# A change to a kernel

A Trainium2 kernel in Tile. Each change is traced through the code before it is run; then its result is given, and at the end why.

## The inputs

From the reference program:

~~~python
kernel_name = 'mk_rec_standalone_d1_rec_eca47e'
def setup_inputs(seed: int = 0):
    np.random.seed(seed)
    _w = jnp.asarray
    def _rec_inputs():
        import jax
        import jax.numpy as jnp
        _rk = jax.random.key(seed)
        r_x = -0.000520686 + 1.00062 * jax.random.normal(jax.random.fold_in(_rk, 1), (4096, 32, 16), jnp.float32)
        return r_x
    r_x = _rec_inputs()
    def _L0_rec_setup():
        import jax, jax.numpy as jnp
        import numpy as np
        EPS = 1e-05
        ROWS, FIELDS, EMB = (4096, 32, 16)
        def _batchnorm(h, gamma, beta):
            mean = jnp.mean(h, axis=(0, 2), keepdims=True)
            var = jnp.var(h, axis=(0, 2), keepdims=True)
            return (h - mean) * jax.lax.rsqrt(var + EPS) * gamma[None, :, None] + beta[None, :, None]
        def _cin_layer(out, x, W, b, gamma, beta):
            r, _, e = x.shape
            h = jnp.einsum('rne,rfe->rnfe', out, x).reshape(r, -1, e)
            h = jnp.einsum('rce,oc->roe', h, W) + b[None, :, None]
            return _batchnorm(h, gamma, beta)
        key = jax.random.key(seed)
        k = jax.random.split(key, 5)
        x = jax.random.normal(k[0], (ROWS, FIELDS, EMB), dtype=jnp.float32)
        W1 = jax.random.normal(k[1], (128, 1024), dtype=jnp.float32) * (1.0 / np.sqrt(1024))
        b1 = jax.random.normal(k[2], (128,), dtype=jnp.float32) * 0.01
        W2 = jax.random.normal(k[3], (128, 2048), dtype=jnp.float32) * (1.0 / np.sqrt(2048))
        b2 = jax.random.normal(k[4], (128,), dtype=jnp.float32) * 0.01
        g1 = jnp.ones((128,), jnp.float32)
        beta1 = jnp.zeros((128,), jnp.float32)
        g2 = jnp.ones((128,), jnp.float32)
        beta2 = jnp.zeros((128,), jnp.float32)
        return {'x': x, 'W1': W1, 'b1': b1, 'g1': g1, 'beta1': beta1, 'W2': W2, 'b2': b2, 'g2': g2, 'beta2': beta2}
    _L0_rec_all = _L0_rec_setup()
    _L0_rec_in = {k: v for k, v in _L0_rec_all.items() if k in ('W1', 'b1', 'g1', 'beta1', 'W2', 'b2', 'g2', 'beta2', )}
    del _L0_rec_all
    return {
        "r_x": r_x,
        "L0_rec_W1": _L0_rec_in["W1"],
        "L0_rec_b1": _L0_rec_in["b1"],
        "L0_rec_g1": _L0_rec_in["g1"],
        "L0_rec_beta1": _L0_rec_in["beta1"],
        "L0_rec_W2": _L0_rec_in["W2"],
        "L0_rec_b2": _L0_rec_in["b2"],
        "L0_rec_g2": _L0_rec_in["g2"],
        "L0_rec_beta2": _L0_rec_in["beta2"],
    }
~~~

## The kernel

This version passes the check below.

~~~python
from contextlib import ExitStack, nullcontext
import concourse.bass as bass
import concourse.tile as tile
from concourse import mybir
from concourse._compat import with_exitstack
FP = mybir.dt.float32
AF = mybir.ActivationFunctionType
ALU = mybir.AluOpType
AX = mybir.AxisListType
P = 128
ROWS, FIELDS, EMB = 4096, 32, 16
SITES = ROWS * EMB
HALF = SITES // 2
T = 512
NC = HALF // T
NT = 2 * NC
RT = T // EMB
KEEP = 64
EPS = 1e-5
WRAP = 48
GROUP = 8
SG = 20
LAST = 4
STAGES = (3, 0, 1, 2)
DIFF = 16
BEGIN = 6
ENDING = 4
@with_exitstack
def tile_cin(ctx: ExitStack, tc: tile.TileContext, xa, xb, xr, w1, w1m, w2, bn, out):
    nc = tc.nc
    const = ctx.enter_context(tc.tile_pool(name="const", bufs=1))
    dram = ctx.enter_context(tc.tile_pool(name="dram", bufs=1, space=bass.MemoryType.DRAM))
    sums = ctx.enter_context(tc.tile_pool(name="sums", bufs=1))
    spool = ctx.enter_context(tc.tile_pool(name="spool", bufs=2))
    epool = ctx.enter_context(tc.tile_pool(name="epool", bufs=2))
    xpool = ctx.enter_context(tc.tile_pool(name="xpool", bufs=1))
    bpool = ctx.enter_context(tc.tile_pool(name="bpool", bufs=2))
    apool = ctx.enter_context(tc.tile_pool(name="apool", bufs=6))
    psum = ctx.enter_context(tc.tile_pool(name="psum", bufs=6, space=bass.MemoryType.PSUM))
    factors = ctx.enter_context(tc.tile_pool(name="factors", bufs=2, space=bass.MemoryType.PSUM))
    low, high = slice(0, KEEP), slice(KEEP, P)
    def load_bn():
        bn_sb = const.tile([P, 6], FP, tag="bn", name="bn_sb")
        nc.scalar.dma_start(bn_sb, bn)
        return bn_sb
    eps = const.tile([P, 1], FP, tag="eps", name="eps")
    nc.vector.memset(eps, EPS)
    nc.scalar.activation(const.tile([P, 1], FP, tag="sd", name="table"), eps, AF.Sqrt)
    class Stats:
        def __init__(self, name, tiles, more):
            self.name = name
            full, rest = divmod(tiles - LAST, SG)
            self.sizes = [SG] * full + [rest] * (rest > 0) + [LAST]
            n = len(self.sizes)
            self.groups = const.tile([P, n + more, 3], FP, tag=f"groups{name}", name=f"groups{name}")
            self.more = self.groups[:, n:]
            for g, size in enumerate(self.sizes):
                nc.vector.memset(self.groups[:, g, 0:1], float(size * T))
            self.group = self.at = 0
        def add(self, h):
            if self.at == 0:
                self.stats = spool.tile([P, SG, 6], FP, tag=f"stats{self.name}", name=f"stats{self.name}")
            nc.vector.bn_stats(self.stats[:, self.at, :], h)
            self.at += 1
            if self.at == self.sizes[self.group]:
                group = self.groups[:, self.group]
                nc.vector.bn_aggr(group[:, 1:3], self.stats[:, : self.at].rearrange("p a b -> p (a b)"))
                nc.vector.tensor_scalar(group[:, 2:3], group[:, 2:3], float(self.at * T), None, ALU.mult)
                self.at = 0
                self.group += 1
    class ScaleShift:
        def __init__(self, ss, rows, groups, gamma, beta, factor=1.0):
            self.groups = groups.rearrange("p a b -> p (a b)")[rows]
            self.gamma, self.beta, self.factor, self.ss = gamma[rows], beta[rows], factor, ss[rows]
            mv = const.tile([P, 2], FP, tag="mv", name="mv")
            columns = (const.tile([P, 1], FP, tag=tag, name=tag) for tag in ("sd", "ve", "mean", "r", "c", "rg"))
            self.mv = mv[rows]
            self.sd, self.half_ve, self.mean, self.r, self.c, self.rg = (column[rows] for column in columns)
            self.eps = eps[rows]
        def moments(self):
            return nc.vector.bn_aggr(self.mv, self.groups)
        def root(self):
            return nc.scalar.activation(self.sd, self.mv[:, 1:2], AF.Sqrt, bias=self.eps)
        def negatives(self):
            nc.vector.tensor_scalar(self.half_ve, self.mv[:, 1:2], EPS, -0.5, ALU.add, ALU.mult)
            return nc.vector.tensor_scalar(self.mean, self.mv[:, 0:1], -self.factor, None, ALU.mult)
        def inverse(self):
            nc.vector.reciprocal(self.r, self.sd)
            return nc.vector.tensor_scalar(self.c, self.r, self.r, self.half_ve, ALU.mult, ALU.mult)
        def scaled(self):
            return nc.scalar.activation(self.rg, self.r, AF.Identity, scale=self.gamma)
        def results(self):
            nc.vector.tensor_scalar(self.ss[:, 0:1], self.c, 1.5, self.rg, ALU.add, ALU.mult)
            return nc.vector.tensor_scalar(self.ss[:, 1:2], self.mean, self.ss[:, 0:1], self.beta, ALU.mult, ALU.add)
        def all(self):
            for step in (self.moments, self.root, self.negatives, self.inverse, self.scaled, self.results):
                step()
    def load_a(c, i):
        a = apool.tile([P, 2 * T], FP, tag="a", name="a")
        nc.sync.dma_start(a, hs[c][16 * i : 16 * (i + 1), :].unsqueeze(1).to_broadcast([16, 8, 2 * T]))
        return a
    def load_b(c):
        b = bpool.tile([P, 4, T], FP, tag="b", name="b")
        at = xb.offset + 2 * c * WRAP * T
        nc.sync.dma_start(b, bass.AP(xb.tensor, at, [[0, 16], [4 * T, 8], [1, 4 * T]]))
        return b
    def load_bx(c):
        bx = bpool.tile([P, 4, T], FP, tag="bx", name="bx")
        at = xb.offset + ((2 * c + 1) * WRAP + 2) * T
        nc.sync.dma_start(bx[:, 2:4], bass.AP(xb.tensor, at, [[0, 16], [4 * T, 8], [1, 2 * T]]))
        d = diffs[c // DIFF][c % DIFF * 8 : (c % DIFF + 1) * 8, :]
        to = bx[:, 0:2].rearrange("p q t -> p (q t)")
        nc.sync.dma_start(to, d.unsqueeze(0).to_broadcast([16, 8, 2 * T]))
        return bx
    xs = xpool.tile([P, 2, 2 * T], FP, tag="x", name="xs")
    xd = xpool.tile([P, 2 * T], FP, tag="xd", name="xd")
    def load_x(g, k):
        at = xb.offset + ((2 * DIFF * g + 1) * WRAP + 2 * k) * T
        nc.sync.dma_start(xs[:, k], bass.AP(xb.tensor, at, [[2 * WRAP * T, DIFF], [4 * T, 8], [1, 2 * T]]))
    def negate(part):
        x = xs[:, 0, part * T : (part + 1) * T]
        return nc.scalar.activation(x, x, AF.Identity, scale=-1.0)
    def difference(part):
        to = slice(part * T // 2, (part + 1) * T // 2)
        return nc.vector.tensor_reduce(xd[:, to], xs[:, :, to].rearrange("p k t -> p t k"), AX.X, ALU.add)
    def store_difference(g):
        return nc.scalar.dma_start(diffs[g], xd)
    EARLY = [(12, lambda: load_x(0, 1)), (16, lambda: load_x(0, 0)), (41, lambda: store_difference(0))]
    EARLY += [(30 + 2 * k, lambda k=k: negate(k)) for k in range(2)]
    EARLY += [(34 + 2 * k, lambda k=k: difference(k)) for k in range(4)]
    EARLY += [(72, lambda: load_b(0)), (80, lambda: load_bx(0))]
    EARLY += [(88 + 8 * k, lambda i=i: load_a(0, i)) for k, i in enumerate(STAGES)]
    early = []
    loads = []
    def loaded(c):
        if c == 0:
            b, bx, *a = early[-6:]
        else:
            with tc.issue_after(loads[-1].ins):
                b, bx = load_b(c), load_bx(c)
                a = [load_a(c, i) for i in STAGES]
        return dict(zip(STAGES, a)), b, bx
    lasts = {}
    def queue(engine, make):
        with tc.issue_after(lasts[engine].ins) if engine in lasts else nullcontext():
            lasts[engine] = make()
        return lasts[engine]
    ones = epool.tile([P, T], FP, tag="ed", name="ones")
    nc.vector.memset(ones, 1.0)
    begun = factors.tile([P, T], FP, tag="f", name="begun")
    for _ in range(BEGIN):
        nc.tensor.matmul(begun, ones[:, :P], ones, start=True, stop=True)
    select = bpool.tile([KEEP, 4, 16, 8], FP, tag="b", name="select")
    nc.gpsimd.memset(select, 1.0)
    nc.gpsimd.affine_select(
        out=select,
        in_=select,
        pattern=[[-16, 4], [-1, 16], [0, 8]],
        compare_op=ALU.is_equal,
        fill=0.0,
        base=0,
        channel_multiplier=1,
    )
    spread = const.tile([KEEP, P], FP, tag="spread", name="spread")
    block = const.tile([KEEP, 4], FP, tag="block", name="block")
    hs = [dram.tile([KEEP, 2 * T], FP, tag=f"h{c}", name=f"h{c}") for c in range(NC)]
    diffs = [dram.tile([P, 2 * T], FP, tag=f"x{g}", name=f"x{g}") for g in range(NC // DIFF)]
    d1 = sums.tile([P, ROWS // 2], FP, tag="sum", name="d1")
    stats1 = Stats(1, NT - ENDING, 2 * ENDING)
    ss1 = const.tile([P, 2], FP, tag="ss1", name="ss1")
    with ExitStack() as one:
        lpool = one.enter_context(tc.tile_pool(name="lpool", bufs=4))
        rpool = one.enter_context(tc.tile_pool(name="rpool", bufs=1))
        opool = one.enter_context(tc.tile_pool(name="opool", bufs=2))
        kpool = one.enter_context(tc.tile_pool(name="kpool", bufs=3))
        zpool = one.enter_context(tc.tile_pool(name="zpool", bufs=4))
        wpool = one.enter_context(tc.tile_pool(name="wpool", bufs=1))
        def load_rem(g):
            r = rpool.tile([P, 2 * T], FP, tag="r", name="r")
            with tc.issue_after(loads[-1].ins) if loads else nullcontext():
                nc.sync.dma_start(r, bass.AP(xr.tensor, xr.offset + g * P * 2 * T, [[2 * T, P], [1, 2 * T]]))
            return r
        def load_main(t):
            a = lpool.tile([P, 2 * T], FP, tag="a", name="a")
            nc.sync.dma_start(
                a, bass.AP(xa.tensor, xa.offset + t * FIELDS * 2 * T, [[2 * T, FIELDS], [0, 4], [1, 2 * T]])
            )
            b = lpool.tile([P, 2 * T], FP, tag="b", name="b")
            at_b = bass.AP(xb.tensor, xb.offset + (t * WRAP + 2) * T, [[T, FIELDS], [4 * T, 4], [1, 2 * T]])
            loads.append(nc.sync.dma_start(b, at_b))
            return a, b
        w1_sb = wpool.tile([P, 6, P], FP, tag="w1", name="w1_sb")
        nc.scalar.dma_start(w1_sb, w1)
        w1m_sb = zpool.tile([P, 6, P], FP, tag="z", name="w1m_sb")
        nc.scalar.dma_start(w1m_sb, w1m)
        bn_sb = load_bn()
        w2_sb = const.tile([P, 16, P], FP, tag="w2", name="w2_sb")
        s_sb = const.tile([P, 4, 4, 2, KEEP], FP, tag="s", name="s_sb")
        neg_sb = const.tile([P, 2, 2, KEEP], FP, tag="neg", name="neg_sb")
        b1, g1, beta1, b2, g2, beta2 = (bn_sb[:, k : k + 1] for k in range(6))
        nc.gpsimd.tensor_tensor(w1_sb, w1_sb, w1m_sb, ALU.add)
        def combine_weights():
            w = w2_sb.rearrange("p (i j) o -> p i j o", j=4)
            a11, a21, a12, a22 = (w[:, :, j : j + 2, m] for j in (0, 2) for m in (low, high))
            s1, s2, s3, s4 = (s_sb[:, k] for k in range(4))
            minus = []
            for q in range(2):
                minus.append((neg_sb[:, q, 0], a21[:, STAGES[0], q], a11[:, STAGES[0], q], ALU.subtract))
                nc.vector.tensor_scalar(neg_sb[:, q, 1], a21[:, STAGES[0], q], -1.0, None, ALU.mult)
            for to, x, y, op in (
                (s1, a21, a22, ALU.add),
                (s2, s1, a11, ALU.subtract),
                (s3, a11, a21, ALU.subtract),
                (s4, a12, s2, ALU.subtract),
                *minus,
            ):
                nc.vector.tensor_tensor(to, x, y, op)
        pss = {}
        eds = {}
        late_evictions = []
        kept = {}
        def finish(t):
            c, half = divmod(t, 2)
            ps = pss.pop(t)
            to = slice(half * KEEP, (half + 1) * KEEP)
            if half == 0:
                eds[c] = epool.tile([P, T], FP, tag="ed", name="ed")
                kept[c] = kpool.tile([KEEP, 2 * T], FP, tag="h", name="kept")
            ed = eds[c]
            e = opool.tile([P, T], FP, tag="e", name="e")
            nc.scalar.activation(e, ps, AF.Identity, bias=b1)
            stats1.add(e)
            h = kept[c]
            nc.scalar.activation(h[:, half * T : (half + 1) * T], ps[:KEEP, :], AF.Identity, bias=b1[:KEEP])
            if half == 1:
                nc.scalar.dma_start(hs[c], kept.pop(c))
            done = nc.scalar.activation(ed[to, :], ps[KEEP:, :], AF.Identity, bias=b1[KEEP:])
            if half == 1:
                sum_direct(c)
            return done
        def sum_direct(c):
            return nc.vector.tensor_reduce(
                d1[:, c * RT : (c + 1) * RT],
                eds.pop(c).rearrange("p (r e) -> p r e", e=EMB),
                AX.X,
                ALU.add,
            )
        def leftovers(r):
            zr = rpool.tile([P, T], FP, tag="zr", name="zr")
            nc.vector.tensor_tensor(zr, r[:, :T], r[:, T:], ALU.mult)
            return zr
        def add_leftovers(t, zr):
            for k in range(4):
                rows = slice(32 * k, 32 * (k + 1))
                ended = t == k == 0
                nc.tensor.matmul(
                    pss[t + k], w1_sb[rows, 4 + t % GROUP // 4, :], zr[rows, :], start=not ended, stop=ended
                )
        def multiply_main(z, a, b, k):
            n = k.stop - k.start
            return nc.vector.tensor_tensor(
                z[:, k],
                a.rearrange("p (a t) -> p a t", a=2)[:, k].unsqueeze(2).to_broadcast([P, n, 2, T]),
                b.rearrange("p (b t) -> p b t", b=2).unsqueeze(1).to_broadcast([P, n, 2, T]),
                ALU.mult,
            )
        ending = NT - ENDING
        main = [load_main(0)]
        r = load_rem(0)
        for t in range(NT - ENDING):
            s = t % GROUP
            if s == 4 and t + 4 < NT:
                r = load_rem(t // GROUP + 1)
            if t + 1 < NT:
                main.append(load_main(t + 1))
            if s == 0 and t > 0:
                zr = leftovers(r)
            z = zpool.tile([P, 2, 2, T], FP, tag="z", name="z")
            for k in (slice(0, 1), slice(1, 2)) if t == 0 else (slice(0, 2),):
                product = multiply_main(z, *main[0], k)
            main.pop(0)
            if t == 0:
                with tc.issue_after(product.ins):
                    zr = leftovers(r)
            if s % 4 == 0:
                for k in range(4):
                    pss[t + k] = psum.tile([P, T], FP, tag="ps", name="ps")
            if s % 4 == 0 and t > 0:
                add_leftovers(t, zr)
            for m in range(4):
                nc.tensor.matmul(
                    pss[t], w1_sb[:, m, :], z[:, m // 2, m % 2, :], start=(t == m == 0), stop=(t > 0 and m == 3)
                )
            if t == 0:
                add_leftovers(t, zr)
            if t > 0 and t < ending - 1:
                evicted = finish(t - 1)
            if t == 20:
                combine_weights()
                b1_swapped = const.tile([P, 1], FP, tag="b1s", name="b1_swapped")
                for x, y in ((low, high), (high, low)):
                    nc.vector.tensor_copy(b1_swapped[x], b1[y])
            if t == 0:
                continue
            with tc.issue_after(loads[-1].ins), tc.issue_after(product.ins), tc.issue_after(evicted.ins):
                if t == 12:
                    nc.vector.tensor_reduce(spread, select.rearrange("k i n f -> k (n f) i"), AX.X, ALU.max)
                if t == 14:
                    nc.vector.tensor_reduce(block, select.rearrange("k i n f -> k i (n f)"), AX.X, ALU.max)
                if t == 6:
                    nc.sync.dma_start(w2_sb, w2)
                for at, load in EARLY:
                    if t == at:
                        early.append(load())
        half_of = (low, high)
        def matmul(ps, w, z, start, stop):
            queue("pe", lambda: nc.tensor.matmul(ps, w, z, start=start, stop=stop))
        def add_halves(banks, zs, direct, ks, begun, ended):
            for m in range(4):
                for k in ks:
                    matmul(
                        banks[k][half_of[(k + direct) % 2]],
                        w1_sb[:, m, half_of[direct]],
                        zs[k][:, m // 2, m % 2, :],
                        m == 0 and not begun,
                        m == 3 and ended,
                    )
        def add_leftovers_halves(banks, zr, direct, begun):
            for k in range(ENDING):
                rows = slice(32 * k, 32 * (k + 1))
                to = banks[k][half_of[(k + direct) % 2]]
                matmul(to, w1_sb[rows, 5, half_of[direct]], zr[rows, :], k not in begun, k in begun)
        zs = []
        for k in range(ENDING):
            if k + 1 < ENDING:
                main.append(load_main(ending + k + 1))
            zs.append(zpool.tile([P, 2, 2, T], FP, tag="z", name="z"))
            queue("dve", lambda: multiply_main(zs[k], *main.pop(0), slice(0, 2)))
        with tc.issue_after(lasts["dve"].ins):
            for t in (ending - 2, ending - 1):
                evicted = finish(t)
        banks = [psum.tile([P, T], FP, tag="ps", name="ps") for _ in range(ENDING)]
        add_leftovers_halves(banks, zr, 0, ())
        for c in range(NC - ENDING // 2, NC):
            ks = tuple(2 * c + half - ending for half in range(2))
            add_halves(banks, zs, 0, ks, True, True)
            h = kpool.tile([KEEP, 2 * T], FP, tag="h", name="kept")
            for half, k in enumerate(ks):
                at = half_of[half]
                to = h[:, half * T : (half + 1) * T]
                bias = (b1, b1_swapped)[half][at]
                with tc.issue_after(evicted.ins):
                    queue("act", lambda: nc.scalar.activation(to, banks[k][at], AF.Identity, bias=bias))
                stats = stats1.more[low, 2 * k : 2 * k + 2].rearrange("p a b -> p (a b)")
                queue("dve", lambda: nc.vector.bn_stats(stats, to))
            nc.scalar.dma_start(hs[c], h)
        kept_ss = ScaleShift(ss1, low, stats1.groups, g1, beta1)
        queue("dve", kept_ss.moments)
        queue("act", kept_ss.root)
        queue("dve", kept_ss.negatives)
        queue("dve", kept_ss.inverse)
        queue("act", kept_ss.scaled)
        queue("dve", kept_ss.results)
        blocks = const.tile([KEEP, 4, 2], FP, tag="blocks", name="blocks")
        queue(
            "dve",
            lambda: nc.vector.tensor_tensor(
                blocks,
                block.unsqueeze(2).to_broadcast([KEEP, 4, 2]),
                ss1[low, 0:2].unsqueeze(1).to_broadcast([KEEP, 4, 2]),
                ALU.mult,
            ),
        )
        keep_ps = factors.tile([P, 4, 2], FP, tag="f", name="keep_ps")
        keep = const.tile([P, 4, 2], FP, tag="keep", name="keep")
        for c in range(NC - ENDING // 2, NC):
            eds[c] = epool.tile([P, T], FP, tag="ed", name="ed")
            ks = tuple(2 * c + half - ending for half in range(2))
            if c < NC - 1:
                add_halves(banks, zs, 1, ks, False, False)
                add_leftovers_halves(banks, zr, 1, ks)
                matmul(keep_ps, spread, blocks, True, True)
                queue("dve", lambda: nc.vector.tensor_copy(keep, keep_ps))
            else:
                add_halves(banks, zs, 1, ks, True, True)
            for half, k in enumerate(ks):
                at = half_of[1 - half]
                bias = (b1, b1_swapped)[half][at]
                to = eds[c][half_of[half]]
                def evict(to=to, at=at, bias=bias, k=k):
                    return nc.scalar.activation(to, banks[k][at], AF.Identity, bias=bias)
                if c < NC - 1:
                    queue("act", evict)
                else:
                    late_evictions.append(evict)
    direct = const.tile([P, 2], FP, tag="direct", name="direct")
    def direct_factors():
        for half in range(2):
            for k, factor in enumerate((1.0, float(EMB))):
                to = direct[half * KEEP : (half + 1) * KEEP, k : k + 1]
                last = nc.scalar.activation(to, ss1[high, k : k + 1], AF.Identity, scale=factor)
        return last
    def scale_direct(part):
        d = d1[:, part * T : (part + 1) * T]
        return nc.scalar.activation(d, d, AF.Identity, scale=direct[:, 0:1], bias=direct[:, 1:2])
    def write_direct():
        for half in range(2):
            nc.sync.dma_start(
                out[:KEEP, half * (ROWS // 2) : (half + 1) * (ROWS // 2)],
                d1[half * KEEP : (half + 1) * KEEP, :],
            )
    z2pool = ctx.enter_context(tc.tile_pool(name="z2pool", bufs=3))
    tpool = ctx.enter_context(tc.tile_pool(name="tpool", bufs=2))
    cpool = ctx.enter_context(tc.tile_pool(name="cpool", bufs=1))
    d2 = sums.tile([P, 2, NC, RT], FP, tag="sum2", name="d2")
    MOST = NC - 2
    groups_x = const.tile([P, 5, 3], FP, tag="groupsx", name="groups_x")
    groups2 = const.tile([P, 2, 5, 3], FP, tag="groups2", name="groups2")
    for group in (groups_x, groups2[:, 0]):
        nc.vector.memset(group[:, 0, 0:1], float(MOST * T))
    groups_of = (groups_x, groups2[:, 0])
    squares = const.tile([P, 2, MOST], FP, tag="squares", name="squares")
    totals = const.tile([P, 2, 4], FP, tag="totals", name="totals")
    first = const.tile([P, 2, 6], FP, tag="first", name="first")
    center = const.tile([P, 2, 1], FP, tag="center", name="center")
    moments = const.tile([P, 2, 4], FP, tag="moments", name="moments")
    unread = cpool.tile([P, T], mybir.dt.bfloat16, tag="unread", name="unread")
    def find_center():
        for s in range(2):
            done = nc.vector.bn_aggr(moments[:, s, 0:2], first[:, s])
        return done
    def add_square(c, s, e):
        return nc.scalar.activation(
            unread, e[:, s], AF.Square, bias=center[:, s], accum_out=squares[:, s, c : c + 1]
        )
    def sum_up(to, source, scale=1.0):
        return nc.scalar.activation(
            unread[:, : source.shape[-1]], source, AF.Identity, scale=scale, accum_out=to
        )
    def add_total(g, s):
        d = d2[:, s, 16 * g : min(16 * (g + 1), MOST)].rearrange("p c r -> p (c r)")
        return sum_up(totals[:, s, g : g + 1], d)
    def most(s):
        n = MOST * T
        mean, total, off, square = (moments[:, s, k : k + 1] for k in range(4))
        group = groups_of[s][:, 0]
        yield lambda: sum_up(total, totals[:, s], scale=1.0 / n)
        yield lambda: sum_up(square, squares[:, s])
        yield lambda: nc.scalar.activation(group[:, 1:2], total, AF.Identity)
        yield lambda: nc.scalar.activation(off, total, AF.Square, bias=center[:, s])
        yield lambda: nc.scalar.activation(group[:, 2:3], off, AF.Identity, scale=float(-n), bias=square)
    def swap_group(which):
        for x, y in ((low, high), (high, low)):
            last = nc.scalar.activation(groups2[x, 1, which], groups_x[y, which], AF.Identity)
        return last
    beta2_emb = const.tile([P, 1], FP, tag="beta2e", name="beta2_emb")
    nc.scalar.activation(beta2_emb, beta2, AF.Identity, scale=float(EMB))
    b2_swapped = const.tile([P, 1], FP, tag="b2s", name="b2_swapped")
    for x, y in ((low, high), (high, low)):
        nc.vector.tensor_copy(b2_swapped[x], b2[y])
    direct_stats = const.tile([P, ENDING // 2, 6], FP, tag="dstats", name="direct_stats")
    direct_ss = ScaleShift(ss1, high, stats1.groups, g1, beta1)
    def stats_direct(k):
        for half, rows in enumerate((low, high)):
            to = stats1.more[high, 4 * k + 2 * half : 4 * k + 2 * half + 2].rearrange("p a b -> p (a b)")
            source = direct_stats[rows, k]
            sums_left.append(lambda to=to, source=source: nc.scalar.activation(to, source, AF.Identity))
        return nc.vector.bn_stats(direct_stats[:, k], eds[NC - ENDING // 2 + k])
    def moments_direct():
        direct_ss.moments()
        sums_left.append(direct_ss.root)
        return direct_ss.negatives()
    def inverse_direct():
        sums_left.append(direct_ss.scaled)
        return direct_ss.inverse()
    idle = [lambda k=k: stats_direct(k) for k in range(ENDING // 2)]
    idle += [lambda c=c: sum_direct(c) for c in range(NC - ENDING // 2, NC)]
    idle += [moments_direct, inverse_direct, direct_ss.results]
    def dve(make):
        return queue("dve", make)
    def act(to, source, **scale_bias):
        return queue("act", lambda: nc.scalar.activation(to, source, AF.Identity, **scale_bias))
    def add(to, x, y):
        return dve(lambda: nc.vector.tensor_tensor(to, x, y, ALU.add))
    def multiply(z, a, b):
        a = a.unsqueeze(1).unsqueeze(1).to_broadcast([P, 2, 2, T])
        dve(lambda: nc.vector.tensor_tensor(z, a, b.rearrange("p (k q) t -> p k q t", k=2), ALU.mult))
    def multiply_part(z, a, b, q):
        a = a.unsqueeze(1).to_broadcast([P, 2, T])
        dve(lambda: nc.vector.tensor_tensor(z[:, :, q], a, b.rearrange("p (k q) t -> p k q t", k=2)[:, :, q], ALU.mult))
    def factor(a, i, half):
        f = factors.tile([P, T], FP, tag="f", name="f")
        act(f, a[:, half * T : (half + 1) * T], scale=keep[:, i, 0:1], bias=keep[:, i, 1:2])
        return f
    def weights(i, q):
        w = [w2_sb[:, 4 * i + j, m] for j in (q, 2 + q) for m in (low, high)]
        return w + [s_sb[:, k, i, q, :] for k in range(4)]
    class Sums:
        def __init__(self):
            banks = [psum.tile([P, T], FP, tag="ps", name=name) for name in ("x21", "x62", "x34", "x57")]
            x21, x62, x34, x57 = self.banks = banks
            self.of = {
                0: x21[low], 1: x21[high], 6: x62[low], 2: x62[high], 3: x34[low], 4: x34[high], 5: x57[low], 7: x57[high]
            }
            self.started = set()
        def matmul(self, x, w, b, stop=False):
            start = x not in self.started
            self.started.add(x)
            queue("pe", lambda: nc.tensor.matmul(self.of[x], w, b, start=start, stop=stop))
    def sum_products(z, b11):
        t2 = tpool.tile([P, 2, T], FP, tag="t2", name="t2")
        t14 = tpool.tile([P, 2, 2, T], FP, tag="t14", name="t14")
        queue("pool", lambda: nc.gpsimd.tensor_tensor(t2[:, 0], z[:, 1, 0], z[:, 0, 0], ALU.add))
        add(t2[:, 1], z[:, 1, 1], b11)
        twice = t2.unsqueeze(1).to_broadcast([P, 2, 2, T])
        queue("pool", lambda: nc.gpsimd.tensor_tensor(t14, z[:, 2:4], twice, ALU.subtract))
        return t2, t14
    class Stage:
        def __init__(self, sums_, i, z, t, ends):
            self.sums, self.ends = sums_, ends
            self.w = [weights(i, q) for q in range(2)]
            self.b11, self.t3, self.b22, self.b21 = ([z[:, k, q] for q in range(2)] for k in range(4))
            if t is not None:
                t2, t14 = t
                self.t2, self.t1, self.t4 = ([x[:, q] for q in range(2)] for x in (t2, t14[:, 0], t14[:, 1]))
        def one(self, x, k, b, q):
            self.sums.matmul(x, self.w[q][k], b[q], self.ends and q == 1)
        def ordinary(self):
            for q in range(2):
                a11, a21, a12, a22, s1, s2, s3, s4 = self.w[q]
                minus_s3, minus_a21 = (neg_sb[:, q, k] for k in range(2))
                for x, u, y, v in ((3, s4, 2, a11), (5, s1, 4, a21)):
                    self.sums.matmul(x, u, self.b22[q])
                    self.sums.matmul(y, v, self.b11[q])
                for x, u, y, v in ((3, minus_s3, 2, a12), (5, minus_a21, 4, a22)):
                    self.sums.matmul(x, u, self.t3[q])
                    self.sums.matmul(y, v, self.b21[q])
        def x2(self):
            for q, x in ((1, 0), (0, 2)):
                self.sums.matmul(x, self.w[q][2], self.b21[q], self.ends)
        def x31(self):
            for q in range(2):
                self.one(3, 7, self.b22, q)
                self.one(1, 0, self.b11, q)
        def x67(self):
            for q in range(2):
                self.one(6, 5, self.t2, q)
                self.one(7, 6, self.t3, q)
        def x54(self):
            for q in range(2):
                self.one(5, 4, self.t1, q)
                self.one(4, 3, self.t4, q)
    def combine(c, sums_):
        x21, x62, x34, x57 = sums_.banks
        both = cpool.tile([P, T], FP, tag="both", name="both")
        act(both[low], x21[high])
        act(both[high], x21[high], bias=b2_swapped[high])
        e = cpool.tile([P, 2, T], FP, tag="e", name="e")
        act(e[high, 0], x21[low])
        yield
        add(both, both, x62)
        yield
        u2 = cpool.tile([P, T], FP, tag="u2", name="u2")
        act(u2[low], both[low], bias=b2[low])
        act(u2[high], both[low], bias=b2_swapped[low])
        yield
        u3 = cpool.tile([P, T], FP, tag="u3", name="u3")
        add(u3, u2, x57)
        yield
        act(e[low, 0], u3[high])
        act(x57[high], both[high])
        yield
        add(e[:, 1], u3, x34)
        add(e[:, 0], e[:, 0], x57)
        yield
        if c == 0:
            for s in range(2):
                dve(lambda: nc.vector.bn_stats(first[:, s], e[:, s]))
            dve(find_center)
            for s in range(2):
                act(center[:, s], moments[:, s, 0:1], scale=-1.0)
        if c < MOST:
            queue("act", lambda: add_square(c, 0, e))
        else:
            at = slice(1 + 2 * (c - MOST), 3 + 2 * (c - MOST))
            for s in range(2):
                stats = groups_of[s][:, at].rearrange("p a b -> p (a b)")
                dve(lambda: nc.vector.bn_stats(stats, e[:, s]))
                if s == 0:
                    queue("act", lambda: swap_group(at))
        yield
        if c < MOST:
            queue("act", lambda: add_square(c, 1, e))
        yield
        dve(
            lambda: nc.vector.tensor_reduce(
                d2[:, :, c, :], e.rearrange("p s (r e) -> p s r e", e=EMB), AX.X, ALU.add
            )
        )
        if c % 16 == 15 or c == MOST - 1:
            sums_left.extend(lambda s=s: add_total(c // 16, s) for s in range(2))
        if c == MOST - 1:
            for s in range(2):
                sums_left.extend(most(s))
            sums_left.append(lambda: swap_group(slice(0, 1)))
        yield
    sums_left = late_evictions
    steps, steps_before = iter(()), iter(())
    waiting = None
    following = loaded(0)
    f1 = factor(following[0][STAGES[0]], STAGES[0], 0)
    for c in range(NC):
        raw, b, bx = following
        sums_ = Sums()
        g = c // DIFF + 1
        if g < NC // DIFF:
            if c % DIFF == 2:
                with tc.issue_after(loads[-1].ins):
                    for k in range(2):
                        load_x(g, k)
            if c % DIFF == 4:
                for k in range(2):
                    queue("act", lambda: negate(k))
                idle += [lambda k=k: difference(k) for k in range(4)]
            if c % DIFF == 13:
                queue("act", lambda: store_difference(g))
        for k, i in enumerate(STAGES):
            z = z2pool.tile([P, 4, 2, T], FP, tag="zz", name="zz")
            t = None
            if c == k == 0:
                f2 = factor(raw[i], i, 1)
                for q in range(2):
                    multiply_part(z[:, 0::3], f1, b, q)
                    multiply_part(z[:, 1:3], f2, bx, q)
            else:
                multiply(z[:, 0::3], f1, b)
                if k == 1:
                    next(steps, None)
                f2 = factor(raw[i], i, 1)
                b11 = factors.tile([P, T], FP, tag="f", name="b11")
                act(b11, z[:, 0, 1])
                if k == 1:
                    next(steps, None)
                multiply(z[:, 1:3], f2, bx)
                t = sum_products(z, b11)
            if k == 0:
                next(steps_before, None)
            elif k < 3:
                next(steps, None)
            elif idle:
                dve(idle.pop(0))
            if k < 3:
                f1 = factor(raw[STAGES[k + 1]], STAGES[k + 1], 0)
            elif c + 1 < NC:
                following = loaded(c + 1)
                f1 = factor(following[0][STAGES[0]], STAGES[0], 0)
            next(steps, None)
            for _ in range(min(len(sums_left), 4 if c == NC - 1 else 1)):
                queue("act", sums_left.pop(0))
            stage = Stage(sums_, i, z, t, k == 3)
            if waiting:
                waiting.x54()
            if c == k == 0:
                stage.ordinary()
            else:
                stage.x2()
                stage.x31()
                stage.x67()
            if c > 0 or k > 0:
                waiting = stage
            if c == 9 and k == 2:
                queue("act", direct_factors)
            if 10 <= c < 14 and k == 2:
                queue("act", lambda: scale_direct(c - 10))
            if c == 15 and k == 2:
                with tc.issue_after(loads[-1].ins):
                    write_direct()
        steps, steps_before = combine(c, sums_), steps
    waiting.x54()
    assert not sums_left and not idle
    next(steps_before)
    for _ in range(8):
        next(steps)
    ss2 = const.tile([P, 2], FP, tag="ss2", name="ss2")
    ScaleShift(ss2, slice(0, P), groups2.rearrange("p s g k -> p (s g) k"), g2, beta2_emb, float(EMB)).all()
    swapped = const.tile([P, 2], FP, tag="swapped", name="swapped")
    dx, dy = (d2[:, s].rearrange("p c r -> p (c r)") for s in range(2))
    part = ROWS // 4
    def write(engine, d, k, places):
        for half, m, first in places:
            at = first + k * part
            to = out[KEEP + m * KEEP : KEEP + (m + 1) * KEEP, at : at + part]
            engine.dma_start(to, d[half, k * part : (k + 1) * part])
    def scale(d, k, ss):
        d = d[:, k * part : (k + 1) * part]
        dve(lambda: nc.vector.tensor_scalar(d, d, ss[:, 0:1], ss[:, 1:2], ALU.mult, ALU.add))
    in_x = ((low, 1, ROWS // 2), (high, 0, 0))
    in_y = ((high, 1, 0), (low, 0, ROWS // 2))
    scale(dy, 0, ss2)
    write(nc.sync, dy, 0, in_y)
    act(swapped[low], ss2[high])
    act(swapped[high], ss2[low])
    act(dx[:, :part], dx[:, :part], scale=swapped[:, 0:1], bias=swapped[:, 1:2])
    write(nc.scalar, dx, 0, in_x)
    with tc.issue_after(lasts["dve"].ins):
        next(steps)
    scale(dy, 1, ss2)
    write(nc.sync, dy, 1, in_y)
    scale(dx, 1, swapped)
    write(nc.scalar, dx, 1, in_x)
def kernel(**inputs):
    import numpy as np
    import concourse.bacc as bacc
    from concourse.bass_utils import run_bass_kernel_spmd
    x = np.asarray(inputs["r_x"])
    w1 = np.asarray(inputs["L0_rec_W1"])
    w2 = np.asarray(inputs["L0_rec_W2"])
    xt = x.transpose(1, 0, 2).reshape(FIELDS, 2, NC, T).transpose(2, 1, 0, 3).reshape(NT, FIELDS, T)
    n = np.arange(FIELDS)
    xa = np.stack([xt, xt[:, (n + 2) % FIELDS]], axis=2)
    xb = xt[:, np.arange(WRAP) % FIELDS]
    xr = np.stack([xt[:, :16], xt[:, 16:]], axis=2).reshape(NT // GROUP, GROUP // 4, 4, 16, 2, T)
    xr = xr.transpose(0, 2, 1, 3, 4, 5).reshape(NT // GROUP, P, 2, T)
    w1nf = w1.reshape(P, FIELDS, FIELDS)
    w1t = np.zeros((P, 6, P), w1.dtype)
    w1m = np.zeros((P, 6, P), w1.dtype)
    for a in range(2):
        for b in range(2):
            for g in range(4):
                i, j = (n + 2 * a) % FIELDS, (n + 4 * g + 2 + b) % FIELDS
                w1t[4 * n + g, 2 * a + b] = w1nf[:, i, j].T
                if (i != j).all():
                    w1m[4 * n + g, 2 * a + b] = w1nf[:, j, i].T
    lo = np.arange(16)
    for q in range(4):
        for u in range(2):
            w1t[32 * q + 16 * u + lo, 4 + u] = w1nf[:, lo, lo + 16].T
            w1m[32 * q + 16 * u + lo, 4 + u] = w1nf[:, lo + 16, lo].T
    w2t = np.ascontiguousarray(w2.reshape(P, 4, 16, 8, 4).transpose(2, 3, 1, 4, 0)).reshape(P, 16, P)
    bn = np.stack(
        [np.asarray(inputs[f"L0_rec_{k}"]) for k in ("b1", "g1", "beta1", "b2", "g2", "beta2")], axis=1
    )
    nc = bacc.Bacc("TRN2", target_bir_lowering=False, num_devices=1)
    arrays, args = {}, []
    for name, a in (("xa", xa), ("xb", xb), ("xr", xr), ("w1", w1t), ("w1m", w1m), ("w2", w2t), ("bn", bn)):
        a = np.ascontiguousarray(a)
        arrays[f"in_{name}"] = a
        args.append(
            nc.dram_tensor(f"in_{name}", a.shape, mybir.dt.from_np(a.dtype), kind="ExternalInput").ap()
        )
    out = nc.dram_tensor("out", (KEEP + P, ROWS), FP, kind="ExternalOutput").ap()
    with tile.TileContext(nc) as tc:
        tile_cin(tc, *args, out)
    r = run_bass_kernel_spmd(nc, [arrays], core_ids=[0])
    return np.ascontiguousarray(r.results[0]["out"].T)
~~~

## The check

Each version is built for the chip and then run in the instruction-level simulator with its race detector on. The run must end, and the outputs must be finite and agree with the reference within bounds. A version can fail by a data race, a semaphore race, a deadlock, NaN or inf, wrong values, a read of memory that it has not written, or a refusal by the build. The simulator fills memory that was never written with NaN and refuses most reads of bytes that still belong to an earlier tile. Tile gives a tile its slot at its first write; tiles of one tag take their slots in the order in which the code first writes them, while other ready work may be reordered; a deadlock over slots is found when the kernel is built.

## Change 1, to the kernel above

~~~diff
--- before.py
+++ after.py
@@ -507,10 +507,12 @@
             start = x not in self.started
             self.started.add(x)
             queue("pe", lambda: nc.tensor.matmul(self.of[x], w, b, start=start, stop=stop))
-    def sum_products(z, b11):
+    def sum_first(z):
         t2 = tpool.tile([P, 2, T], FP, tag="t2", name="t2")
+        queue("pool", lambda: nc.gpsimd.tensor_tensor(t2[:, 0], z[:, 1, 0], z[:, 0, 0], ALU.add))
+        return t2
+    def sum_rest(z, b11, t2):
         t14 = tpool.tile([P, 2, 2, T], FP, tag="t14", name="t14")
-        queue("pool", lambda: nc.gpsimd.tensor_tensor(t2[:, 0], z[:, 1, 0], z[:, 0, 0], ALU.add))
         add(t2[:, 1], z[:, 1, 1], b11)
         twice = t2.unsqueeze(1).to_broadcast([P, 2, 2, T])
         queue("pool", lambda: nc.gpsimd.tensor_tensor(t14, z[:, 2:4], twice, ALU.subtract))
@@ -571,6 +573,10 @@
         act(x57[high], both[high])
         yield
         add(e[:, 1], u3, x34)
+        yield
+        if 0 < c < MOST:
+            queue("act", lambda: add_square(c, 1, e))
+        yield
         add(e[:, 0], e[:, 0], x57)
         yield
         if c == 0:
@@ -580,7 +586,8 @@
             for s in range(2):
                 act(center[:, s], moments[:, s, 0:1], scale=-1.0)
         if c < MOST:
-            queue("act", lambda: add_square(c, 0, e))
+            for s in range(2 if c == 0 else 1):
+                queue("act", lambda: add_square(c, s, e))
         else:
             at = slice(1 + 2 * (c - MOST), 3 + 2 * (c - MOST))
             for s in range(2):
@@ -588,9 +595,6 @@
                 dve(lambda: nc.vector.bn_stats(stats, e[:, s]))
                 if s == 0:
                     queue("act", lambda: swap_group(at))
-        yield
-        if c < MOST:
-            queue("act", lambda: add_square(c, 1, e))
         yield
         dve(
             lambda: nc.vector.tensor_reduce(
@@ -642,13 +646,12 @@
                 if k == 1:
                     next(steps, None)
                 multiply(z[:, 1:3], f2, bx)
-                t = sum_products(z, b11)
-            if k == 0:
-                next(steps_before, None)
-            elif k < 3:
-                next(steps, None)
-            elif idle:
+                t2 = sum_first(z)
+            next(steps_before if k == 0 else steps, None)
+            if k == 3 and idle:
                 dve(idle.pop(0))
+            if c > 0 or k > 0:
+                t = sum_rest(z, b11, t2)
             if k < 3:
                 f1 = factor(raw[STAGES[k + 1]], STAGES[k + 1], 0)
             elif c + 1 < NC:
~~~

### Trace

1. The hunks in order.
 - `sum_products` splits into `sum_first` (pool writes `t2[:, 0]`) and `sum_rest` (DVE writes `t2[:, 1]`, pool writes `t14`). Tags `t2` and `t14` are unchanged.
 - `combine`: after `add(e[:, 1], u3, x34)` come two yields with `add_square(c, 1, e)` between them for `0 < c < MOST`. `add(e[:, 0], e[:, 0], x57)` follows.
 - `combine`: after the statistics, `add_square` runs for both `s` if c is 0, else only for `s = 0`.
 - `combine`: the old yield and `add_square(c, 1, e)` before the final reduce are removed.
 - Main loop: `next(steps_before if k == 0 else steps, None)` now runs for k = 3 too. `sum_rest` follows it.

2. Constants: SITES = 65536, HALF = 32768, NC = 64, MOST = 62, RT = 32. `groups2` is [128, 2, 5, 3], and `d2` is [128, 2, 64, 32].

3. First suspicion: does `t2` exist wherever `sum_rest` runs? At c = k = 0 both calls are skipped, and `stage.ordinary()` uses no `t`. For every other (c, k) the else branch has called `sum_first(z)`. The pool reads `z[:, 1, 0]` and `z[:, 0, 0]`, both written by the two `multiply` calls. All operands are in SBUF. `b11` is in PSUM and is read only by the DVE `add`. It closes.

4. Is there a slot cycle on tag `f` with 2 buffers? The first writes run f1, f2, b11, then the next f1. b11 reuses the slot of f1, whose reader is the earlier multiply. The next f1 reuses the slot of f2, read by `multiply(z[:, 1:3], f2, bx)`. The next f2 reuses the slot of b11, read by the add in `sum_rest`, which is issued before that f2. The combine segment now placed ahead of this add needs only results of the previous chunk. No cycle.

5. Segments of the new `combine`:
 - S1: x21 copied to `both` and `e[high, 0]`. S2: add x62. S3: u2. S4: u3. S5: `e[low, 0]` and `x57[high]`.
 - S6: `e[:, 1]`. S7: square of s = 1. S8: `e[:, 0]`.
 - S9: statistics or square of s = 0. S10: reduce into `d2` and the `sums_left` additions.
 The old generator had nine: S6 held both adds, S7 the statistics, S8 the second square, S9 the reduce.

6. Trips of `steps` in one chunk: k = 0 end gives S1. k = 1 gives S2, S3, S4 in the middle and S5 at the end. k = 2 gives S6 and S7. k = 3 gives S8 and S9. The next chunk's k = 0 gives S10 through `steps_before`. That is 9 + 1 = 10, so chunks 0 to 62 are completed: for chunk 62, the nine run at c = 63 and `next(steps_before)` after the loop runs its S10.

7. Does the one-buffer tile `e` suffer? S10 of chunk c - 1 is called in the middle of k = 0, and S1 of chunk c, which first writes the new `e`, at the end of k = 0. The square in S7 reads `e[:, 1]` written by S6. For c = 0 both squares come after `center` is written in S9. For c = 1, S7 comes a whole chunk later. Column s = 1 of `squares` is thus written for every c below 62. It closes.

8. PSUM tag `ps`, 6 banks, 4 for each chunk. Chunk c + 1 takes two free banks and the ones of x21(c) and x62(c), released by S1 and S2 during its k = 0 and k = 1. Chunk c + 2 takes x34(c) and x57(c); their last readers are S6 and S8, issued by k = 3 of chunk c + 1. The delay of x57's read to S8 stays ahead of that first write. No deadlock from it.

9. `sums_left` for MOST: S10 of combine(61) runs at c = 63, k = 0, the same place as the old S9. Adding 2 + 5 + 5 + 1 = 13 entries with up to 4 taken in each of four trips drains them. The assert holds for them, and the idle order is unchanged apart from one step before it and `sum_rest` now after it.

10. The tail has no diff hunk. It reads `next(steps_before)`, then `for _ in range(8): next(steps)`, where `steps` is combine(63). Which segments are run? S1 to S8, so the last one is `add(e[:, 0], e[:, 0], x57)`. In the old form eight calls took in the statistics at S7; now they sit in S9 and are outstanding.

11. What does S9 write for c = 63? `at = slice(1 + 2 * 1, 3 + 2 * 1)` = 3:5. `bn_stats` writes `groups_x[:, 3:5]` and `groups2[:, 0, 3:5]`; `swap_group(at)` writes `groups2[:, 1, 3:5]`. Chunk 62 covers 1:3 and `swap_group(slice(0, 1))` plus the memset and `most` cover 0. No other line writes columns 3:5 of `groups2`.

12. The next line is `ScaleShift(ss2, ..., groups2.rearrange(...)...).all()`. Its `moments` is `nc.vector.bn_aggr(self.mv, self.groups)` over all ten triples. Four of them (both s, columns 3 and 4) are 12 floats in each partition with no earlier write. Could a reordering put S9 first? S9 is traced after this read, so the dependency is a write after a read, which holds it behind. The read therefore meets unwritten bytes on every schedule.

13. The sole later `next(steps)` after `write(nc.scalar, dx, 0, in_x)` runs S9, not S10. Nothing calls S10 for chunk 63. `d2[:, :, 63, :]` is never written, yet `scale(dy, 1, ss2)` covers flat columns 1024 to 2047, so c = 32 to 63, and reads it. `scale(dx, 1, swapped)` does likewise. This is a second unwritten read, in 32 columns each.

14. Is the memory possibly already filled by another tile? `groups2` has its own tag in `const`, with bufs=1, opened first, and that pool stays open; `d2` has its own tag `sum2` in `sums`. The bytes are therefore unwritten, and hold the simulator's NaN fill, rather than stale valid data.

15. Weighing: the queue moves, slots and PSUM banks hold. The generator grew from nine to ten segments while the tail still draws 8 + 1. The first fault to be met is the `bn_aggr` read of `groups2` columns 3:5, certain on every schedule; `d2` chunk 63 follows. NaN in `ss2` would be the consequence of that same read, so the forecast is a read of memory never written, with NaN as the nearest alternative wording.

Verdict before the run: it reads memory that it has not written, or goes out of bounds (chance of passing: 2 in 100).

### Result

The version read memory that it had not written, or went out of bounds.

~~~text
RuntimeError: Attempt to read data for sbuf tensor groups2_2812 (id: 717) accessed memory that's partially uninitialized
~~~

## Trying a fix

Steps 10 to 12 already found this fault: `groups2_2812` is the `groups2` tile, whose columns 3:5 await segment S9 of `combine(63)`. `range(8)` stops at S8, before `bn_aggr`. A repair must draw nine segments there; the later `next(steps)` then runs S10, which also cures step 13's `d2` read.

~~~diff
--- before.py
+++ after.py
@@ -683,5 +683,5 @@
     assert not sums_left and not idle
     next(steps_before)
-    for _ in range(8):
+    for _ in range(9):
         next(steps)
     ss2 = const.tile([P, 2], FP, tag="ss2", name="ss2")
~~~

Nine calls finish the `bn_stats` writes and `swap_group(at)` for 3:5 before `moments`; the tenth writes `d2[:, :, 63, :]` before `scale(dy, 1, ss2)`. S10 ends in a yield, so no StopIteration arises. No tile or byte is added. The remaining risk is a fault hidden in the reordered queues of `sum_first`, `sum_rest` and the squares; the slots of `f`, `t2` and `ps` are released by earlier work, so passing is likely. Chance of passing: 94 in 100.

The patched version passed the check.

The run confirms that nine calls followed by the later `next(steps)` leave no unwritten read and give values within bounds; the patched version was not run on a chip. The patch cures the fault: it draws the missing segment before its reader and adds no other order. It keeps the whole change. The code shows no other place to mend, since the draws inside the chunk loop cover all ten segments for chunks 0 to 61, and `next(steps_before)` after the loop draws the tenth for chunk 62.

## Why change 1 failed

A `next` on `combine` runs one segment, so the calls before a reader have to reach the last segment that writes for it. The rule comes from the code. Before the change the statistics were the seventh of nine segments; eight calls included them, and the later call ran the reduce. By the code a chip would be harmed too: it would form the factors from leftover bytes and scale a `d2` slice that was never summed.

The trace in hindsight. The forecast was right, and by the real cause. Steps 10 to 12 decided it, resting on the recount in step 5. Step 4 is false in one phrase, "needs only results of the previous chunk": for k = 0 the segment ahead of the add comes from `steps_before`, which is `combine(c - 2)`; its finding of no cycle stands. The result confirms the unwritten read of `groups2`. The second fault, in step 13, follows from the code but was not reached by the run; the patched version does not have it, since its later `next(steps)` runs the reduce. The patched version's pass supports, for the simulator, the closings on slots, PSUM banks and queue moves.

To carry over. When a change adds or removes a `yield` in a generator advanced by hand, or moves work past one, recount the segments against every place that calls `next`, the loop after the last chunk included, and list what the last chunk has written before its first reader.
